# A change to a kernel

A Trainium2 kernel in raw Bass. Each change is traced through the code before it is run; then its result is given, and at the end why.

## The inputs

From the reference program:

~~~python
kernel_name = 'mk_decoder_preln_d1_seqx_r4_12dfd0'
~~~

The reference program's inputs, by name, type and shape:

~~~text
x: float32 [8, 256, 256]
ctx_1024: float32 [8, 256, 256]
mask_BxSxS2_bk1: bool [8, 256, 256]
L0_attn_W_K: float32 [16, 64, 256]
L0_attn_W_Q: float32 [16, 64, 256]
L0_attn_W_V: float32 [16, 64, 256]
L0_attn_W_O: float32 [256, 1024]
L0_xattn_wq: float32 [256, 256]
L0_xattn_bq: float32 [256]
L0_xattn_wk: float32 [256, 256]
L0_xattn_bk: float32 [256]
L0_xattn_wv: float32 [256, 256]
L0_xattn_bv: float32 [256]
L0_xattn_wo: float32 [256, 256]
L0_xattn_bo: float32 [256]
L0_ffn_router_w: float32 [8, 256]
L0_ffn_router_b: float32 [8]
L0_ffn_w1: float32 [8, 2048, 256]
L0_ffn_b1: float32 [8, 2048]
L0_ffn_w2: float32 [8, 256, 1024]
L0_ffn_b2: float32 [8, 256]
~~~

## The kernel

This version passes the check below. Parts that the changes do not touch are left out, as marked.

~~~python
from contextlib import ExitStack
import concourse.bass as bass
from concourse import mybir
F32 = mybir.dt.float32
BF16 = mybir.dt.bfloat16
I32 = mybir.dt.int32
U8 = mybir.dt.uint8
ALU = mybir.AluOpType
ACT = mybir.ActivationFunctionType
AX_X = mybir.AxisListType.X
P = 128
B, S, D = 8, 256, 256
T = S // P
KT = D // P
H, DH = 16, 64
PAIRS = H // 2
CDH = D // H
HPC = P // CDH
GROUP = 4
E, HID = 8, 1024
TOK = B * S
EPS = 1e-5
BIG = 1e30
XBIG = 1e20
REGION = TOK + P
NTILE = 2 * TOK // P + E - 1
NTAB = NTILE + 1
PAIRED = (NTILE - 3) // 2
L1_ORDER = (0, 2, 1, 3)
ROW = D + E + 1
U = 2 * H
S_RING, P_RING = 3, 8
T_RING = 4
QK_FILLS, FILLS = 8, 12
ROUTER_AT = {0: (0, 1), 1: (2,), 2: (3,), 7: (4, 5), 8: (6, 7), 9: (8, 9), 10: (10, 11), 11: (12, 13),
             12: (14, 15, 16), 14: (17, 18), 15: (19, 20), 16: (21, 22), 17: (23, 24), 18: (25, 26, 27)}
ROUTER_STEPS = 28
RSTD_AT, TURN_AT, EVAC_AT, LOGITS_AT, EXP_AT, RANK_AT = 0, 4, 4, 6, 13, 15
LAG_T, LAG_V = 4, 5
class Signal:
    def __init__(self, sem, per, off=0):
        self.sem, self.per, self.off = sem, per, off
    def at(self, b, n):
        return b * self.per + (n + self.off)
def build(nc, x, ctx_t, mask, wq, wk, wv, wo, cwq, cwk, cwv, cwo, cbq, cbk, cbv, cbo,
          rw, rb, w1, b1, w2, b2, out):
    stack = ExitStack()
    with stack:
        def sb(name, shape, dt=F32):
            return stack.enter_context(nc.sbuf_tensor(name, shape, dt))
        def sig(name, per, off=0):
            return Signal(stack.enter_context(nc.semaphore(name)), per, off)
        bank = [stack.enter_context(nc.psum_tensor(f"bank{i}", [P, 512], F32)) for i in range(8)]
        dispatched = nc.dram_tensor("dispatched", [E * REGION + P, ROW], F32).ap()
        w_qkv = sb("w_qkv", [P, 3, KT, H * DH])
        wo_sb = sb("wo_sb", [P, PAIRS, D])
        cw = sb("cw", [P, 4, KT, D])
        cbq_sb = sb("cbq_sb", [P, KT])
# ... lines 59 to 65 left out
        before = sb("before", [P, P], BF16)
# ... lines 67 to 72 left out
        x_in = sb("x_in", [P, T, D])
        x_norm = sb("x_norm", [P, T, D])
        x_norm_T = sb("x_norm_T", [P, KT, S])
        ctxT_in = sb("ctxT_in", [P, KT, S])
        mask_in = sb("mask_in", [P, T, S], U8)
        cmask = sb("cmask", [P, T, S])
        xn = sb("xn", [P, T, D])
        xnT = sb("xnT", [P, KT, S])
        q_pad = sb("q_pad", [P, PAIRS, 2, S])
        k_T = sb("k_T", [P, PAIRS, S])
        v_sb = sb("v_sb", [P, T, H * DH])
        z_T = sb("z_T", [P, PAIRS, S])
        x1 = sb("x1", [P, T, D])
        cq_T = sb("cq_T", [P, KT, S])
        cq_pad = sb("cq_pad", [P, KT, HPC, S])
# ... lines 88 to 163 left out
        xn_ready = [sig(f"xn{i}_ready", 1) for i in (1, 2, 3)]
# ... lines 165 to 167 left out
        q_evac = sig("q_evac", 8)
        kv_evac = sig("kv_evac", 8)
        scores_ready = sig("scores_ready", U)
        masked_ready = sig("masked_ready", U, 3)
# ... lines 172 to 178 left out
        o_evac = sig("o_evac", PAIRS + H // GROUP, 2)
        attn_out = sig("attn_out", 1)
        x1_done = sig("x1_done", 1)
# ... lines 182 to 208 left out
        table_chain = stack.enter_context(nc.semaphore("table_chain"))
# ... lines 210 to 227 left out
        NW = 15
        def evacs(u):
            return (u + 1) // 4, u + 1 - (u + 1) // 4
        def wait_evac(eng, b, u):
            if u % 4 == 3:
                eng.wait_ge(pt_evac_act.sem, pt_evac_act.at(b, evacs(u)[0]))
            else:
                eng.wait_ge(pt_evac_dve.sem, pt_evac_dve.at(b, evacs(u)[1]))
        def blocks(u):
            return 3 if u < H else 4
        def before_ring(u, ring):
            return u - ring + 1 if u % H >= ring else u - u % H
        def fill_bank(n):
            return bank[(n + 3) % 6] if n < QK_FILLS else bank[n - QK_FILLS]
        block = stack.enter_context(nc.Block())
        @block.sync
        def _(sp):
            sp.sem_inc(x2_free.sem, 1)
            sp.dma_start(x_norm[:], x[0]).then_inc(x_norm_loaded.sem, 16)
            for i, w in enumerate((wq, wk, wv)):
                sp.dma_start(w_qkv[:, i], w).then_inc(w_in.sem, 16)
            sp.dma_start(wo_sb[:], wo).then_inc(w_in.sem, 16)
            for i, w in enumerate((cwq, cwk, cwv, cwo)):
                sp.dma_start(cw[:, i], w).then_inc(w_in.sem, 16)
            sp.dma_start(cbq_sb[:], cbq).then_inc(w_in.sem, 16)
            sp.dma_start(cbk_sb[:], cbk).then_inc(w_in.sem, 16)
# ... lines 254 to 260 left out
            def load_w(e):
                slot = e % 2
                sp.dma_start(w1_ring[:, bass.ds(slot, 1), :], w1[bass.ds(e, 1)].rearrange("e p n -> p e n")).then_inc(w_loaded.sem, 16)
                sp.dma_start(w2_ring[:, bass.ds(slot, 1), :], w2[bass.ds(e, 1)].rearrange("e p n -> p e n")).then_inc(w_loaded.sem, 16)
                sp.dma_start(b2_ring[:, bass.ds(slot, 1), :],
                             b2[bass.ds(e, 1), :].rearrange("e n -> () e n").broadcast_to((P, 1, D))).then_inc(w_loaded.sem, 16)
            def load_b1(e):
                sp.dma_start(b1_ring[:, bass.ds(e % 2, 1), :],
                             b1[bass.ds(e, 1), :].rearrange("e n -> () e n").broadcast_to((P, 1, 2 * HID))).then_inc(b1_loaded.sem, 16)
            def came(e):
                sp.wait_ge(w_loaded.sem, w_loaded.at(e, 48))
                sp.sem_inc(passed.sem, 1)
                sp.wait_ge(b1_loaded.sem, b1_loaded.at(e, 16))
                sp.sem_inc(passed.sem, 1)
# ... lines 275 to 277 left out
            load_w(0)
            def batch(b, last=False):
                if not last:
                    sp.wait_ge(turned[0].sem, turned[0].at(b, 1))
                    sp.dma_start(x_norm[:], x[b + 1]).then_inc(x_norm_loaded.sem, 16)
                    sp.wait_ge(x1_done.sem, x1_done.at(b, 1))
                    sp.dma_start(x_in[:], x[b + 1]).then_inc(x_loaded.sem, 16)
                    sp.wait_ge(ckv_done.sem, ckv_done.at(b, 2))
                    sp.dma_start(ctxT_in[:], ctx_t[b + 1]).then_inc(ctx_loaded.sem, 16)
                sp.wait_ge(cq_evac.sem, cq_evac.at(b, 2))
                for h8 in range(HPC):
                    r = slice(h8 * CDH, (h8 + 1) * CDH)
                    sp.dma_start(cq_pad[r, :, h8, :], cq_T[r, :, :]).then_inc(cq_spread.sem, 16)
                if not last:
                    sp.wait_ge(cmask_ready.sem, cmask_ready.at(b, 1))
                    sp.dma_start(mask_in[:], mask[b + 1]).then_inc(mask_loaded.sem, 16)
                sp.wait_ge(x2_ready.sem, x2_ready.at(b, 1))
                sp.dma_start(out[bass.ds(b * S, S), :].rearrange("(t p) d -> p t d", p=P), x2[:]).then_inc(x2_stored.sem, 16)
                sp.wait_ge(x2_stored.sem, x2_stored.at(b, 16))
                sp.sem_inc(x2_free.sem, 1)
            with sp.Fori(0, B - 1) as b:
                batch(b)
            batch(B - 1, last=True)
            load_b1(0)
            came(0)
# ... lines 303 to 318 left out
        def _(pool):
# ... lines 320 to 352 left out
            def rsqrt(b, n):
                pool.wait_ge(var_ready[n - 1].sem, var_ready[n - 1].at(b, 1))
                g.tensor_tensor(rstd[:], ve[:], neg_half[:], ALU.pow).then_inc(rstd_ready[n - 1].sem, 1)
            def scatter(b):
                pool.wait_ge(rows_ready.sem, rows_ready.at(b, 1))
                pool.wait_ge(slots_ready.sem, slots_ready.at(b, 1))
                pool.sem_inc(passed.sem, 1)
                for k in range(2):
                    for t in range(T):
                        g.indirect_dma_start(dispatched[:, :], bass.IndirectOffsetOnAxis(ap=slot_i[:, k, t:t + 1], axis=0),
                                             rows[:, t, :], None).then_inc(scattered.sem, 16)
            def batch(b, first=False, last=False):
                for h in range(H):
                    k = h % P_RING
                    pool.wait_ge(recip_ready.sem, recip_ready.at(b, h + 1))
                    for t, cols in enumerate((slice(0, P), slice(P, 3 * P))):
                        ins = g.tensor_tensor(prob[:, k, cols], prob[:, k, cols],
                                              recip[:, k, t:t + 1].broadcast_to((P, (t + 1) * P)), ALU.mult)
                    ins.then_inc(norm_ready.sem, 1)
                    if h == RSTD_AT and not first:
                        rsqrt(b - 1, 3)
                if not last:
                    rsqrt(b + 1, 1)
                if not first:
                    scatter(b - 1)
                rsqrt(b, 2)
                pool.wait_ge(xn_ready[1].sem, xn_ready[1].at(b, 1))
                for t in range(T):
                    ins = g.tensor_tensor(x1[:, t], x1[:, t], cbo_sb[:], ALU.add)
                ins.then_inc(x1b_done.sem, 1)
                pool.wait_ge(mask_loaded.sem, mask_loaded.at(b, 16))
                pool.sem_inc(passed.sem, 1)
                g.tensor_scalar(cmask[:], mask_in[:], XBIG, None, ALU.mult).then_inc(cmask_ready.sem, 1)
                if not first:
                    pool.wait_ge(scattered.sem, scattered.at(b - 1, 64))
                    pool.sem_inc(rows_free.sem, 1)
# ... lines 389 to 397 left out
            def copy_tail(i, c):
                pool.wait_ge(xe_loaded[c % 2].sem, xe_loaded[c % 2].at(i, 16 * (c // 2 + 1)))
                g.tensor_copy(tails[:, bass.ds(i * 2 + c, 1), :].rearrange("p o n -> p (o n)").bitcast(I32),
                              xe[c % 2][:, D:ROW].bitcast(I32)).then_inc(tail_copied.sem, 1)
            def add_out(j, p, first=False):
                if not first:
                    pool.wait_ge(added.sem, added.at(j, 0))
                    pool.sem_inc(passed.sem, 1)
                pool.wait_ge(tail_copied.sem, tail_copied.at(j, 1))
                g.tensor_copy(ids[:], tails[:, bass.ds(j, 1), E:E + 1].rearrange("p o n -> p (o n)").bitcast(I32)).then_inc(ids_ready.sem, 1)
                pool.wait_ge(y2_ready.sem, y2_ready.at(j, 1))
                pool.sem_inc(passed.sem, 1)
                pool.wait_ge(ids_ready.sem, ids_ready.at(j, 1))
                pool.sem_inc(passed.sem, 1)
                g.indirect_dma_start(out[:, :], bass.IndirectOffsetOnAxis(ap=ids[:], axis=0),
                                     y2[p], None, compute_op=ALU.add).then_inc(added.sem, 16)
# ... lines 414 to 426 left out
        def _(act):
            a = nc.scalar
            act.sem_inc(o_evac.sem, 2)
            act.sem_inc(pt_evac_act.sem, 4)
            act.wait_ge(w_in.sem, 16 * NW)
            act.wait_ge(consts.sem, 21)
            def evac_xnT(b, n, src):
                act.wait_ge(turned[n - 1].sem, turned[n - 1].at(b, 1))
                dst = x_norm_T if n == 1 else xnT
                a.copy(dst[:].rearrange("p k s -> p (k s)"), src[:]).then_inc(xnT_ready[n - 1].sem, 1)
            def evac_q(b, f):
                act.wait_ge(fill_done.sem, fill_done.at(b, 2 * f + 1))
                src = fill_bank(2 * f)[:].rearrange("p (c s) -> p c s", c=2)
                for par in range(2):
                    r = slice(64 * par, 64 * par + 64)
                    a.mul(q_pad[r, 2 * f:2 * f + 2, par, :], src[r], -float(DH) ** -0.5).then_inc(q_evac.sem, 1)
            def exps(b, u):
                k = u % H % P_RING
                act.wait_ge(masked_ready.sem, masked_ready.at(b, u + 1))
                w = P if u < H else S
                for t in range(T):
                    lo = t * w
                    hi = lo + w if u >= H else (t + 1) * (t + 2) // 2 * P
                    pr = prob[:, k, lo:hi]
                    if u < H:
                        ins = a.activation(pr, pr, ACT.Exp, bias=nmax[:, k, t:t + 1], scale=-1.0,
                                           accum_out=psum_[:, k, t:t + 1])
                    else:
                        ins = a.activation(pr, pr, ACT.Exp, bias=nmax[:, k, t:t + 1], scale=-1.0)
                ins.then_inc(exp_ready.sem, 1)
            def evac_pt(b, u):
                n = blocks(u) * P
                act.wait_ge(pt_ready.sem, pt_ready.at(b, u + 1))
                act.wait_ge(pv_done.sem, pv_done.at(b, before_ring(u, T_RING)))
                a.copy(prob_T[:, u % H % T_RING, 0:n], bank[4 + u % 2][:, 0:n]).then_inc(pt_evac_act.sem, 1)
            def heads(b, u0, router=False):
                for s in range(u0, u0 + H + LAG_V + 1):
                    if s < u0 + H:
                        exps(b, s)
                    if router and s == EVAC_AT:
                        evac_xnT(b - 1, 3, bank[3])
                    if router and s == EXP_AT:
                        exp_difference(b - 1)
                    u = s - LAG_T
                    if u0 <= u < u0 + H and u % 4 == 3:
                        evac_pt(b, u)
                    u = s - LAG_V - 1
                    if u >= u0 and u0 < H and u % 2 == 1:
                        act.wait_ge(pv_done.sem, pv_done.at(b, u + 1))
                        j = u // 2
                        a.copy(z_T[:, j], bank[6 + j % 2][:, 0:S]).then_inc(o_evac.sem, 1)
                    if u >= u0 and u0 >= H and u % GROUP == GROUP - 1:
                        act.wait_ge(pv_done.sem, pv_done.at(b, u + 1))
                        j = PAIRS + (u - H) // GROUP
                        a.copy(o_T[:, j - PAIRS], bank[6 + j % 2][:, 0:S]).then_inc(o_evac.sem, 1)
            def exp_difference(b):
                act.wait_ge(d_ready.sem, d_ready.at(b, 1))
                a.activation(e2[:], v2[:], ACT.Exp).then_inc(e2_ready.sem, 1)
            def batch(b, first=False, last=False):
                heads(b, 0, router=not first)
                for m in range(KT):
                    act.wait_ge(ckv_done.sem, ckv_done.at(b, 1))
                    a.activation(ck_T[:, m], bank[1][:, m * S:(m + 1) * S], ACT.Identity,
                                 bias=cbk_sb[:, m:m + 1]).then_inc(ck_evac.sem, 1)
                if not last:
                    evac_xnT(b + 1, 1, bank[7])
                    evac_q(b + 1, 0)
                evac_xnT(b, 2, bank[6])
                if not last:
                    for f in range(1, 4):
                        evac_q(b + 1, f)
                heads(b, H)
                evac_xnT(b, 4, bank[7])
            evac_xnT(0, 1, bank[7])
            for f in range(4):
                evac_q(0, f)
            batch(0, first=True)
            with act.Fori(1, B - 1) as b:
                batch(b)
            batch(B - 1, last=True)
            evac_xnT(B - 1, 3, bank[3])
            exp_difference(B - 1)
            act.wait_ge(tables.sem, 2)
# ... lines 510 to 514 left out
            def load_tile(i, c):
                j, p = i * 2 + c, c % 2
                r = act.value_load(tile_row[0:1, bass.ds(j, 1)], min_val=0, max_val=E * REGION)
                act.dma_start(xe[p], dispatched[bass.ds(r, P), :]).then_inc(xe_loaded[p].sem, 16)
            def front(j, p):
                act.wait_ge(xt_ready.sem, xt_ready.at(j, 1))
                act.wait_ge(l1_ready.sem, l1_ready.at(j, -4))
                a.copy(xe_T[p], bank[6][:, 0:KT * P]).then_inc(xt_evac.sem, 1)
            def silu(j, p, half):
                act.wait_ge(hb_ready.sem, hb_ready.at(j, 2 * half + 1))
                act.wait_ge(hid_ready.sem, hid_ready.at(j, -2 + half + 1))
                cols = slice(half * 512, (half + 1) * 512)
                a.activation(hsil[:, cols], hb[p][:, cols], ACT.Silu).then_inc(sil_ready.sem, 1)
            def back(j):
                act.wait_ge(tile_done.sem, tile_done.at(j, 0))
                for c in range(2):
                    act.wait_ge(ht_ready.sem, ht_ready.at(j, c + 1))
                    a.copy(hid_T[:, c * 512:(c + 1) * 512], bank[4 + c][:]).then_inc(ht_evac.sem, 1)
            def scale_y(j, p):
                e = act.value_load(tile_e[0:1, bass.ds(j, 1)], min_val=0, max_val=E - 1)
                act.wait_ge(y1_ready.sem, y1_ready.at(j, 1))
                act.wait_ge(tail_copied.sem, tail_copied.at(j, 1))
                act.wait_ge(ids_ready.sem, ids_ready.at(j, 0))
                w = x_norm_T[:].rearrange("p a b -> p (a b)")[:, bass.ds(j * (E + 1) + e, 1)]
                a.mul(y2[p], y1, w).then_inc(y2_ready.sem, 1)
            def step(i, c, next_=True, load=True):
                j, p = i * 2 + c, c % 2
                back(j - 1)
                silu(j, p, 0)
                if next_:
                    front(j + 1, 1 - p)
                silu(j, p, 1)
                if load:
                    act.wait_ge(tail_copied.sem, tail_copied.at(j, 2))
                    load_tile(i, c + 3)
                scale_y(j - 1, 1 - p)
# ... lines 551 to 569 left out
        def _(dve):
# ... lines 571 to 577 left out
            def stats(b, n, src):
                for t in range(T):
                    ins = v.bn_stats(st[:, t], src[:, t])
                ins.then_inc(ln_chain[n - 1].sem, 1)
            def aggregate(b, n):
                dve.wait_ge(ln_chain[n - 1].sem, ln_chain[n - 1].at(b, 1))
                dve.sem_inc(passed.sem, 1)
                for t in range(T):
                    ins = v.bn_aggr(mv[:, t], st[:, t])
                ins.then_inc(ln_chain[n - 1].sem, 1)
            def variance(b, n):
                dve.wait_ge(ln_chain[n - 1].sem, ln_chain[n - 1].at(b, 2))
                v.tensor_scalar(ve[:], mv[:, :, 1], EPS, None, ALU.add).then_inc(var_ready[n - 1].sem, 1)
            def normalise(b, n, src, dst):
                dve.wait_ge(rstd_ready[n - 1].sem, rstd_ready[n - 1].at(b, 1))
                for t in range(T):
                    ins = v.tensor_scalar(dst[:, t, 0:D], src[:, t], mv[:, t, 0:1], rstd[:, t:t + 1],
                                          ALU.subtract, ALU.mult)
                ins.then_inc(xn_ready[n - 1].sem, 1)
            def norm(b, n, src, dst):
                stats(b, n, src)
                aggregate(b, n)
                variance(b, n)
                normalise(b, n, src, dst)
            def evac_k(b, f):
                dve.wait_ge(fill_done.sem, fill_done.at(b, 2 * f + 2))
                v.tensor_copy(k_T[:, 2 * f:2 * f + 2].rearrange("p c s -> p (c s)"),
                              fill_bank(2 * f + 1)[:]).then_inc(kv_evac.sem, 1)
            def evac_v(b, f):
                t, half = divmod(f, 2)
                dve.wait_ge(fill_done.sem, fill_done.at(b, QK_FILLS + f + 1))
                v.tensor_copy(v_sb[:, t, half * 512:(half + 1) * 512], fill_bank(QK_FILLS + f)[:]).then_inc(kv_evac.sem, 1)
            def mask_max(b, u):
                k = u % H % P_RING
                dve.wait_ge(pt_ready.sem, pt_ready.at(b, before_ring(u, P_RING)))
                dve.wait_ge(scores_ready.sem, scores_ready.at(b, u + 1))
                dve.sem_inc(passed.sem, 1)
                for t in range(T):
                    if u < H:
                        cols, m = (slice(0, P), slice(P, 3 * P))[t], causal
                        ma = m[:, cols]
                    else:
                        cols = slice(t * S, (t + 1) * S)
                        ma = cmask[:, t]
                    ins = v.tensor_tensor_reduce(prob[:, k, cols], bank[u % H % S_RING][:, cols], ma, 1.0, 3e38,
                                                 ALU.add, ALU.min, nmax[:, k, t:t + 1])
                ins.then_inc(masked_ready.sem, 1)
            def spread(c):
                return c[:].rearrange("p (t e) -> p t e", e=1).broadcast_to((P, T, E))
            def router(b, k):
                rc = router_chain
                ranks = bank[3][:, 2 * E * T:4 * E * T].rearrange("p (a t e) -> p a t e", a=2, t=T)
# ... lines 630 to 646 left out
                elif k == 5:
                    v.tensor_reduce(v1[:], lg[:], AX_X, ALU.max).then_inc(rc.sem, 1)
                elif k == 6:
                    v.tensor_tensor(eq[:], lg[:], spread(v1), ALU.is_equal).then_inc(rc.sem, 1)
                elif k == 7:
                    v.tensor_tensor(eq[:], eq[:], rev[:], ALU.mult).then_inc(rc.sem, 1)
                elif k == 8:
                    v.tensor_reduce(mi[:], eq[:], AX_X, ALU.max).then_inc(rc.sem, 1)
                elif k == 9:
                    v.tensor_tensor(oh1[:], rev[:], spread(mi), ALU.is_equal).then_inc(rc.sem, 1)
                elif k == 10:
                    v.scalar_tensor_tensor(lg2[:], oh1[:], -3e38, lg[:], ALU.mult, ALU.add).then_inc(rc.sem, 1)
                elif k == 11:
                    v.tensor_reduce(v2[:], lg2[:], AX_X, ALU.max).then_inc(rc.sem, 1)
                elif k == 12:
                    v.tensor_tensor(eq[:], lg2[:], spread(v2), ALU.is_equal).then_inc(rc.sem, 1)
                elif k == 13:
                    v.tensor_tensor(eq[:], eq[:], rev[:], ALU.mult).then_inc(rc.sem, 1)
                elif k == 14:
                    v.tensor_reduce(mi[:], eq[:], AX_X, ALU.max).then_inc(rc.sem, 1)
                elif k == 15:
                    v.tensor_tensor(oh2[:], rev[:], spread(mi), ALU.is_equal).then_inc(rc.sem, 1)
# ... lines 669 to 693 left out
                elif k == 24:
                    v.tensor_tensor(run[:], ranks[:, 1, 1], run[:], ALU.add).then_inc(rank_used.sem, 1)
                    v.tensor_tensor(rank[:], rank[:], region0[:], ALU.add).then_inc(rc.sem, 1)
                elif k == 25:
                    v.tensor_tensor(wa[:], oh1[:], rank[:], ALU.mult)
                    v.tensor_tensor(eq[:], oh2[:], rank[:], ALU.mult).then_inc(rc.sem, 1)
                elif k == 26:
                    v.tensor_reduce(slotf[:, 0], wa[:], AX_X, ALU.add)
                    v.tensor_reduce(slotf[:, 1], eq[:], AX_X, ALU.add).then_inc(rc.sem, 1)
                elif k == 27:
                    v.tensor_copy(slot_i[:], slotf[:]).then_inc(slots_ready.sem, 1)
                    dve.sem_inc(rc.sem, 1)
            def heads(b, u0, with_router=False):
                for s in range(u0, u0 + H + LAG_T):
                    steps = ROUTER_AT.get(s, ()) if with_router else ()
                    if s < u0 + H:
                        mask_max(b, s)
                    for k in steps[:1]:
                        router(b - 1, k)
                    h = s - 1
                    if u0 == 0 and 0 <= h < H:
                        k = h % H % P_RING
                        dve.wait_ge(exp_ready.sem, exp_ready.at(b, h + 1))
                        v.reciprocal(recip[:, k], psum_[:, k]).then_inc(recip_ready.sem, 1)
                    u = s - LAG_T
                    if u0 <= u < u0 + H and u % 4 != 3:
                        n = blocks(u) * P
                        dve.wait_ge(pt_ready.sem, pt_ready.at(b, u + 1))
                        dve.wait_ge(pv_done.sem, pv_done.at(b, before_ring(u, T_RING)))
                        v.tensor_copy(prob_T[:, u % H % T_RING, 0:n], bank[4 + u % 2][:, 0:n]).then_inc(pt_evac_dve.sem, 1)
                    for k in steps[1:]:
                        router(b - 1, k)
            def batch(b, first=False, last=False):
                heads(b, 0, with_router=not first)
                if not last:
                    dve.wait_ge(x_norm_loaded.sem, x_norm_loaded.at(b + 1, 16))
                    dve.sem_inc(passed.sem, 1)
                    norm(b + 1, 1, x_norm, x_norm)
                dve.wait_ge(x_loaded.sem, x_loaded.at(b, 16))
                dve.wait_ge(attn_out.sem, attn_out.at(b, 1))
                v.tensor_tensor(x1[:].rearrange("p t d -> p (t d)"), bank[7][:],
                                x_in[:].rearrange("p t d -> p (t d)"), ALU.add).then_inc(x1_done.sem, 1)
                dve.wait_ge(x1_done.sem, x1_done.at(b, 1))
                dve.sem_inc(passed.sem, 1)
                norm(b, 2, x1, xn)
                dve.wait_ge(ckv_done.sem, ckv_done.at(b, 2))
                for t in range(T):
                    v.tensor_tensor(cv_sb[:, t, :, 0:CDH],
                                    bank[2][:, t * D:(t + 1) * D].rearrange("p (h c) -> p h c", c=CDH),
                                    cbv_sb[:].rearrange("p (h c) -> p h c", c=CDH), ALU.add).then_inc(cv_evac.sem, 1)
                if not last:
                    evac_k(b + 1, 0)
                dve.wait_ge(cq_done.sem, cq_done.at(b, 1))
                for m in range(KT):
                    v.tensor_scalar(cq_T[:, m], bank[0][:, m * S:(m + 1) * S], cbq_sb[:, m:m + 1],
                                    -float(CDH) ** -0.5, ALU.add, ALU.mult).then_inc(cq_evac.sem, 1)
                if not last:
                    for f in range(1, 4):
                        evac_k(b + 1, f)
                dve.wait_ge(cmask_ready.sem, cmask_ready.at(b, 1))
                heads(b, H)
                for t in range(T):
                    dve.wait_ge(ctx_tr.sem, ctx_tr.at(b, t + 1))
                    o = bank[4 + t][:].rearrange("p (h c) -> p h c", c=32)
                    v.reciprocal(crec[:, t], o[:, :, CDH]).then_inc(crec_ready.sem, 1)
                for t in range(T):
                    dve.wait_ge(crec_ready.sem, crec_ready.at(b, t + 1))
                    o = bank[4 + t][:].rearrange("p (h c) -> p h c", c=32)
                    rc = crec[:, t].rearrange("p (h c) -> p h c", c=1).broadcast_to((P, H, CDH))
                    ins = v.tensor_tensor(ctx_sb[:, t], o[:, :, 0:CDH], rc, ALU.mult)
                ins.then_inc(ctx_ready.sem, 1)
                if not last:
                    for f in range(4):
                        evac_v(b + 1, f)
                dve.wait_ge(cx_out.sem, cx_out.at(b, 1))
                dve.wait_ge(x1b_done.sem, x1b_done.at(b, 1))
                dve.wait_ge(x2_free.sem, x2_free.at(b, 0))
                v.tensor_tensor(x2[:].rearrange("p t d -> p (t d)"), bank[6][:],
                                x1[:].rearrange("p t d -> p (t d)"), ALU.add).then_inc(x2_ready.sem, 1)
                dve.wait_ge(x2_ready.sem, x2_ready.at(b, 1))
                dve.sem_inc(passed.sem, 1)
            dve.wait_ge(x_norm_loaded.sem, x_norm_loaded.at(0, 16))
            norm(0, 1, x_norm, x_norm)
            for f in range(4):
                evac_k(0, f)
            for f in range(4):
                evac_v(0, f)
            batch(0, first=True)
            with dve.Fori(1, B - 1) as b:
                batch(b)
            batch(B - 1, last=True)
            for k in range(ROUTER_STEPS):
                router(B - 1, k)
            table_steps = iter(range(1, 32))
            def step(ins):
                ins.then_inc(table_chain, 1)
                dve.wait_ge(table_chain, next(table_steps))
            dve.wait_ge(rank_used.sem, rank_used.at(B - 1, 1))
# ... lines 792 to 836 left out
            def bias_y(j):
                slot = dve.value_load(tile_slot[0:1, bass.ds(j, 1)], min_val=0, max_val=1)
                dve.wait_ge(tile_done.sem, tile_done.at(j, 1))
                dve.wait_ge(y2_ready.sem, y2_ready.at(j, 0))
                v.tensor_tensor(y1, bank[7][:, 0:D], b2_ring[:, bass.ds(slot, 1), :].rearrange("p o n -> p (o n)"),
                                ALU.add).then_inc(y1_ready.sem, 1)
# ... lines 843 to 850 left out
        def _(pe):
            t_ = nc.tensor
            pe.sem_inc(pt_ready.sem, P_RING)
            pe.sem_inc(pv_done.sem, T_RING)
            pe.sem_inc(tile_done.sem, 1)
            pe.wait_ge(w_in.sem, 16 * NW)
            pe.wait_ge(consts.sem, 21)
            def turn(b, n, src, dst):
                for k in range(KT):
                    for t in range(T):
                        ins = t_.transpose(dst[:, k * S + t * P:k * S + (t + 1) * P], src[:, t, k * P:(k + 1) * P], ident[:])
                ins.then_inc(turned[n - 1].sem, 1)
            def fill(b, n):
                if n >= 6:
                    o = {6: 0, 7: 1, 8: 3, 9: 4, 10: 5, 11: 6}[n]
                    if o % 2 == 0:
                        pe.wait_ge(q_evac.sem, q_evac.at(b, o + 2))
                    else:
                        pe.wait_ge(kv_evac.sem, kv_evac.at(b, (o + 1) // 2))
                bk = fill_bank(n)
                if n < QK_FILLS:
                    f, which = n // 2, n % 2
                    for c in range(2):
                        for k in range(KT):
                            ins = t_.matmul(bk[:, c * S:(c + 1) * S], w_qkv[:, which, k, (2 * f + c) * P:(2 * f + c + 1) * P],
                                            x_norm_T[:, k, :], start=k == 0, stop=k == KT - 1)
                else:
                    t, half = divmod(n - QK_FILLS, 2)
                    for k in range(KT):
                        ins = t_.matmul(bk[:], x_norm_T[:, k, t * P:(t + 1) * P], w_qkv[:, 2, k, half * 512:(half + 1) * 512],
                                        start=k == 0, stop=k == KT - 1)
                ins.then_inc(fill_done.sem, 1)
            def scores(b, u):
                bk = bank[u % H % S_RING]
                pe.wait_ge(masked_ready.sem, masked_ready.at(b, before_ring(u, S_RING)))
                if u < H:
                    m, par = divmod(u, 2)
                    t_.matmul(bk[:, 0:P], q_pad[:, m, par, 0:P], k_T[:, m, 0:P], start=True, stop=True)
                    t_.matmul(bk[:, P:3 * P], q_pad[:, m, par, P:S], k_T[:, m, :], start=True, stop=True).then_inc(scores_ready.sem, 1)
                else:
                    m, h8 = divmod(u - H, HPC)
                    for t in range(T):
                        ins = t_.matmul(bk[:, t * S:(t + 1) * S], cq_pad[:, m, h8, t * P:(t + 1) * P], ck_T[:, m, :], start=True, stop=True)
                    ins.then_inc(scores_ready.sem, 1)
            def probs_T(b, u):
                wait_evac(pe, b, u - 2)
                if u < H:
                    pe.wait_ge(norm_ready.sem, norm_ready.at(b, u + 1))
                else:
                    pe.wait_ge(exp_ready.sem, exp_ready.at(b, u + 1))
                for c in range(blocks(u)):
                    to = c if u < H else (c % 2) * 2 + c // 2
                    ins = t_.transpose(bank[4 + u % 2][:, to * P:(to + 1) * P], prob[:, u % H % P_RING, c * P:(c + 1) * P], ident[:])
                ins.then_inc(pt_ready.sem, 1)
            def times_v(b, u):
                wait_evac(pe, b, u - 1)
                wait_evac(pe, b, u)
                pT = [prob_T[:, h % H % T_RING] for h in (u - 1, u)]
                if u < H:
                    j = u // 2
                    pe.wait_ge(o_evac.sem, o_evac.at(b, j - 1))
                    o = [bank[6 + j % 2][64 * i:64 * i + 64] for i in range(2)]
                    for i, h in enumerate((u - 1, u)):
                        t_.matmul(o[i][:, 0:S], v_sb[:, 0, h * DH:(h + 1) * DH], pT[i][:, 0:S], start=True, stop=False)
                    for i, h in enumerate((u - 1, u)):
                        ins = t_.matmul(o[i][:, P:S], v_sb[:, 1, h * DH:(h + 1) * DH], pT[i][:, S:S + P], start=False, stop=True)
                else:
                    h = u - 1 - H
                    j, c = PAIRS + h // GROUP, h % GROUP
                    if c == 0:
                        pe.wait_ge(o_evac.sem, o_evac.at(b, j - 1))
                    o = [bank[6 + j % 2][32 * (c + i):32 * (c + i) + 32] for i in range(2)]
                    for k in range(T):
                        for i in range(2):
                            ins = t_.matmul(o[i][:, 0:S], cv_sb[:, k, h + i, :], pT[i][:, k * S:(k + 1) * S], start=k == 0, stop=k == T - 1)
                ins.then_inc(pv_done.sem, 2)
            def router_turn(b):
                pe.wait_ge(xn_ready[2].sem, xn_ready[2].at(b, 1))
                turn(b, 3, rows[:, :, 0:D], bank[3])
            def router_logits(b):
                pe.wait_ge(xnT_ready[2].sem, xnT_ready[2].at(b, 1))
                for t in range(T):
                    for k in range(KT):
                        ins = t_.matmul(bank[3][:, t * E:(t + 1) * E], xnT[:, k, t * P:(t + 1) * P], rw_sb[:, k, :],
                                        start=k == 0, stop=k == KT - 1)
                ins.then_inc(logits.sem, 1)
            def router_rank(b):
                pe.wait_ge(hot_ready.sem, hot_ready.at(b, 1))
                hot2 = hot[:].rearrange("p t e -> p (t e)")
                t_.matmul(bank[3][:, 2 * T * E:3 * T * E], before[:], hot2, start=True, stop=True)
                t_.matmul(bank[3][:, 3 * T * E:4 * T * E], ones[:], hot2, start=True, stop=True).then_inc(rank_ready.sem, 1)
            def heads(b, u0, router=False):
                for s in range(u0, u0 + H + LAG_V):
                    if s < u0 + H:
                        scores(b, s)
                    if router and s == TURN_AT:
                        router_turn(b - 1)
                    if router and s == LOGITS_AT:
                        router_logits(b - 1)
                    if router and s == RANK_AT:
                        router_rank(b - 1)
                    if u0 <= s - LAG_T < u0 + H:
                        probs_T(b, s - LAG_T)
                    if u0 <= s - LAG_V < u0 + H and (s - LAG_V) % 2 == 1:
                        times_v(b, s - LAG_V)
            def batch(b, first=False, last=False):
                pe.wait_ge(kv_evac.sem, kv_evac.at(b, 8))
                pe.wait_ge(x2_ready.sem, x2_ready.at(b, 0))
                heads(b, 0, router=not first)
                pe.wait_ge(o_evac.sem, o_evac.at(b, PAIRS))
                for t in range(T):
                    for m in range(PAIRS):
                        ins = t_.matmul(bank[7][:, t * D:(t + 1) * D], z_T[:, m, t * P:(t + 1) * P], wo_sb[:, m, :],
                                        start=m == 0, stop=m == PAIRS - 1)
                ins.then_inc(attn_out.sem, 1)
                pe.wait_ge(ctx_loaded.sem, ctx_loaded.at(b, 16))
                for m in range(KT):
                    for k in range(KT):
                        ins = t_.matmul(bank[1][:, m * S:(m + 1) * S], cw[:, 1, k, m * P:(m + 1) * P], ctxT_in[:, k, :],
                                        start=k == 0, stop=k == KT - 1)
                ins.then_inc(ckv_done.sem, 1)
                for t in range(T):
                    for k in range(KT):
                        ins = t_.matmul(bank[2][:, t * D:(t + 1) * D], ctxT_in[:, k, t * P:(t + 1) * P], cw[:, 2, k, :],
                                        start=k == 0, stop=k == KT - 1)
                ins.then_inc(ckv_done.sem, 1)
                if not last:
                    pe.wait_ge(xn_ready[0].sem, xn_ready[0].at(b + 1, 1))
                    pe.wait_ge(x1_done.sem, x1_done.at(b, 1))
                    turn(b + 1, 1, x_norm, bank[7])
                    pe.wait_ge(xnT_ready[0].sem, xnT_ready[0].at(b + 1, 1))
                    pe.wait_ge(rank_used.sem, rank_used.at(b, 0))
                    fill(b + 1, 0)
                pe.wait_ge(xn_ready[1].sem, xn_ready[1].at(b, 1))
                turn(b, 2, xn, bank[6])
                if not last:
                    fill(b + 1, 1)
                pe.wait_ge(xnT_ready[1].sem, xnT_ready[1].at(b, 1))
                for m in range(KT):
                    for k in range(KT):
                        ins = t_.matmul(bank[0][:, m * S:(m + 1) * S], cw[:, 0, k, m * P:(m + 1) * P], xnT[:, k, :],
                                        start=k == 0, stop=k == KT - 1)
                ins.then_inc(cq_done.sem, 1)
                if not last:
                    fill(b + 1, 2)
                pe.wait_ge(cq_evac.sem, cq_evac.at(b, 2))
                pe.wait_ge(ck_evac.sem, ck_evac.at(b, 2))
                pe.wait_ge(cv_evac.sem, cv_evac.at(b, 2))
                if not last:
                    for n in range(3, QK_FILLS):
                        fill(b + 1, n)
                    pe.wait_ge(q_evac.sem, q_evac.at(b + 1, 8))
                    pe.wait_ge(kv_evac.sem, kv_evac.at(b + 1, 4))
                pe.wait_ge(cq_spread.sem, cq_spread.at(b, 16 * HPC))
                heads(b, H)
                pe.wait_ge(o_evac.sem, o_evac.at(b, PAIRS + H // GROUP))
                for t in range(T):
                    for g in range(H // GROUP):
                        ins = t_.transpose(bank[4 + t][:, g * P:(g + 1) * P], o_T[:, g, t * P:(t + 1) * P], ident[:])
                    ins.then_inc(ctx_tr.sem, 1)
                if not last:
                    pe.wait_ge(masked_ready.sem, masked_ready.at(b, U))
                    fill(b + 1, 8)
                    fill(b + 1, 9)
                pe.wait_ge(ctx_ready.sem, ctx_ready.at(b, 1))
                turn(b, 4, ctx_sb[:].rearrange("p t h c -> p t (h c)"), bank[7])
                if not last:
                    fill(b + 1, 10)
                    fill(b + 1, 11)
                pe.wait_ge(xnT_ready[3].sem, xnT_ready[3].at(b, 1))
                for t in range(T):
                    for k in range(KT):
                        ins = t_.matmul(bank[6][:, t * D:(t + 1) * D], xnT[:, k, t * P:(t + 1) * P], cw[:, 3, k, :],
                                        start=k == 0, stop=k == KT - 1)
                ins.then_inc(cx_out.sem, 1)
            pe.wait_ge(xn_ready[0].sem, xn_ready[0].at(0, 1))
            turn(0, 1, x_norm, bank[7])
            pe.wait_ge(xnT_ready[0].sem, xnT_ready[0].at(0, 1))
            for n in range(FILLS):
                fill(0, n)
            batch(0, first=True)
            with pe.Fori(1, B - 1) as b:
                batch(b)
            batch(B - 1, last=True)
            router_turn(B - 1)
            router_logits(B - 1)
            router_rank(B - 1)
            pe.sem_inc(l1_ready.sem, 8)
            pe.sem_inc(ht_ready.sem, 4)
            pe.wait_ge(tables.sem, 2)
            def turn_x(i, c):
                j, p = i * 2 + c, c % 2
                pe.wait_ge(xe_loaded[p].sem, xe_loaded[p].at(i, 16 * (c // 2 + 1)))
                pe.wait_ge(xt_evac.sem, xt_evac.at(j, 0))
                for k in range(KT):
                    ins = t_.transpose(bank[6][:, k * P:(k + 1) * P], xe[p][:, k * P:(k + 1) * P], ident[:])
                ins.then_inc(xt_ready.sem, 1)
            def layer1(j, p, slot, n):
                c = L1_ORDER[n]
                pe.wait_ge(hb_ready.sem, hb_ready.at(j, -4 + n + 1))
                for k in range(KT):
                    ins = t_.matmul(bank[c][:], xe_T[p][:, k * P:(k + 1) * P],
                                    w1_ring[:, bass.ds(slot, 1), k * 2 * HID + c * 512:k * 2 * HID + (c + 1) * 512].rearrange("p o n -> p (o n)"),
                                    start=k == 0, stop=k == KT - 1)
                ins.then_inc(l1_ready.sem, 1)
            def turn_h(j, p):
                for c in range(2):
                    pe.wait_ge(hid_ready.sem, hid_ready.at(j, c + 1))
                    pe.wait_ge(ht_evac.sem, ht_evac.at(j, -2 + c + 1))
                    for q in range(4):
                        k = 4 * c + q
                        ins = t_.transpose(bank[4 + c][:, q * P:(q + 1) * P], hid[p][:, k * P:(k + 1) * P], ident[:])
                    ins.then_inc(ht_ready.sem, 1)
            def layer2(j):
                slot = pe.value_load(tile_slot[0:1, bass.ds(j, 1)], min_val=0, max_val=1)
                pe.wait_ge(y1_ready.sem, y1_ready.at(j, 0))
                for k in range(8):
                    if k % 4 == 0:
                        pe.wait_ge(ht_evac.sem, ht_evac.at(j, k // 4 + 1))
                    ins = t_.matmul(bank[7][:, 0:D], hid_T[:, k * P:(k + 1) * P],
                                    w2_ring[:, bass.ds(slot, 1), k * D:(k + 1) * D].rearrange("p o n -> p (o n)"),
                                    start=k == 0, stop=k == 7)
                ins.then_inc(tile_done.sem, 1)
# ... lines 1074 to 1098 left out
def kernel(**inputs):
# ... lines 1100 to 1104 left out
    def by_rows(w, lead=()):
        *_, r, n = w.shape
        w = w.reshape(*w.shape[:-2], r // 128, 128, n)
        return _np.ascontiguousarray(_np.swapaxes(w, -3, -2))
# ... lines 1109 to 1132 left out
    args = [nc.dram_tensor(f"in_{n}_dram", v.shape, _mybir.dt.from_np(v.dtype), kind="ExternalInput").ap()
            for n, v in arrays.items()]
    out = nc.dram_tensor("out_0_dram", (TOK + P, D), F32, kind="ExternalOutput").ap()
# ... lines 1136 to 1139 left out
~~~

## The check

Each version is built for the chip and then run in the instruction-level simulator with its race detector on. The run must end, and the outputs must be finite and agree with the reference within bounds. A version can fail by a data race, a semaphore race, a deadlock, NaN or inf, wrong values, a read of memory that it has not written, or a refusal by the build. The simulator fills memory that was never written with NaN and refuses most reads of bytes that still belong to an earlier tile.

## Change 1, to the kernel above

~~~diff
--- before.py
+++ after.py
@@ -32,11 +32,12 @@
 S_RING, P_RING = 3, 8
 T_RING = 4
 QK_FILLS, FILLS = 8, 12
+FILL_BANK = (3, 4, 5, 0, 1, 2, 3, 5, 0, 1, 3, 5)
 ROUTER_AT = {0: (0, 1), 1: (2,), 2: (3,), 7: (4, 5), 8: (6, 7), 9: (8, 9), 10: (10, 11), 11: (12, 13),
              12: (14, 15, 16), 14: (17, 18), 15: (19, 20), 16: (21, 22), 17: (23, 24), 18: (25, 26, 27)}
 ROUTER_STEPS = 28
 RSTD_AT, TURN_AT, EVAC_AT, LOGITS_AT, EXP_AT, RANK_AT = 0, 4, 4, 6, 13, 15
-LAG_T, LAG_V = 4, 5
+LAG_T, LAG_V = 3, 5
 class Signal:
     def __init__(self, sem, per, off=0):
         self.sem, self.per, self.off = sem, per, off
@@ -238,7 +239,7 @@
         def before_ring(u, ring):
             return u - ring + 1 if u % H >= ring else u - u % H
         def fill_bank(n):
-            return bank[(n + 3) % 6] if n < QK_FILLS else bank[n - QK_FILLS]
+            return bank[FILL_BANK[n]]
         block = stack.enter_context(nc.Block())
         @block.sync
         def _(sp):
@@ -484,14 +485,15 @@
                 a.activation(e2[:], v2[:], ACT.Exp).then_inc(e2_ready.sem, 1)
             def batch(b, first=False, last=False):
                 heads(b, 0, router=not first)
+                if not last:
+                    evac_xnT(b + 1, 1, bank[6])
                 for m in range(KT):
                     act.wait_ge(ckv_done.sem, ckv_done.at(b, 1))
                     a.activation(ck_T[:, m], bank[1][:, m * S:(m + 1) * S], ACT.Identity,
                                  bias=cbk_sb[:, m:m + 1]).then_inc(ck_evac.sem, 1)
                 if not last:
-                    evac_xnT(b + 1, 1, bank[7])
                     evac_q(b + 1, 0)
-                evac_xnT(b, 2, bank[6])
+                evac_xnT(b, 2, bank[7])
                 if not last:
                     for f in range(1, 4):
                         evac_q(b + 1, f)
@@ -703,11 +705,15 @@
                 elif k == 27:
                     v.tensor_copy(slot_i[:], slotf[:]).then_inc(slots_ready.sem, 1)
                     dve.sem_inc(rc.sem, 1)
-            def heads(b, u0, with_router=False):
+            def heads(b, u0, with_router=False, last=False):
                 for s in range(u0, u0 + H + LAG_T):
                     steps = ROUTER_AT.get(s, ()) if with_router else ()
                     if s < u0 + H:
                         mask_max(b, s)
+                    if s == 2:
+                        evac_v(b, 3)
+                    if s == H + 2 and not last:
+                        evac_k(b + 1, 3)
                     for k in steps[:1]:
                         router(b - 1, k)
                     h = s - 1
@@ -731,7 +737,7 @@
                     norm(b + 1, 1, x_norm, x_norm)
                 dve.wait_ge(x_loaded.sem, x_loaded.at(b, 16))
                 dve.wait_ge(attn_out.sem, attn_out.at(b, 1))
-                v.tensor_tensor(x1[:].rearrange("p t d -> p (t d)"), bank[7][:],
+                v.tensor_tensor(x1[:].rearrange("p t d -> p (t d)"), bank[0][:],
                                 x_in[:].rearrange("p t d -> p (t d)"), ALU.add).then_inc(x1_done.sem, 1)
                 dve.wait_ge(x1_done.sem, x1_done.at(b, 1))
                 dve.sem_inc(passed.sem, 1)
@@ -748,10 +754,12 @@
                     v.tensor_scalar(cq_T[:, m], bank[0][:, m * S:(m + 1) * S], cbq_sb[:, m:m + 1],
                                     -float(CDH) ** -0.5, ALU.add, ALU.mult).then_inc(cq_evac.sem, 1)
                 if not last:
-                    for f in range(1, 4):
+                    for f in range(1, 3):
                         evac_k(b + 1, f)
                 dve.wait_ge(cmask_ready.sem, cmask_ready.at(b, 1))
-                heads(b, H)
+                heads(b, H, last=last)
+                if not last:
+                    evac_v(b + 1, 0)
                 for t in range(T):
                     dve.wait_ge(ctx_tr.sem, ctx_tr.at(b, t + 1))
                     o = bank[4 + t][:].rearrange("p (h c) -> p h c", c=32)
@@ -763,8 +771,8 @@
                     ins = v.tensor_tensor(ctx_sb[:, t], o[:, :, 0:CDH], rc, ALU.mult)
                 ins.then_inc(ctx_ready.sem, 1)
                 if not last:
-                    for f in range(4):
-                        evac_v(b + 1, f)
+                    evac_v(b + 1, 1)
+                    evac_v(b + 1, 2)
                 dve.wait_ge(cx_out.sem, cx_out.at(b, 1))
                 dve.wait_ge(x1b_done.sem, x1b_done.at(b, 1))
                 dve.wait_ge(x2_free.sem, x2_free.at(b, 0))
@@ -776,7 +784,7 @@
             norm(0, 1, x_norm, x_norm)
             for f in range(4):
                 evac_k(0, f)
-            for f in range(4):
+            for f in range(3):
                 evac_v(0, f)
             batch(0, first=True)
             with dve.Fori(1, B - 1) as b:
@@ -862,7 +870,7 @@
                 ins.then_inc(turned[n - 1].sem, 1)
             def fill(b, n):
                 if n >= 6:
-                    o = {6: 0, 7: 1, 8: 3, 9: 4, 10: 5, 11: 6}[n]
+                    o = max(m for m in range(n) if FILL_BANK[m] == FILL_BANK[n])
                     if o % 2 == 0:
                         pe.wait_ge(q_evac.sem, q_evac.at(b, o + 2))
                     else:
@@ -939,10 +947,18 @@
                 hot2 = hot[:].rearrange("p t e -> p (t e)")
                 t_.matmul(bank[3][:, 2 * T * E:3 * T * E], before[:], hot2, start=True, stop=True)
                 t_.matmul(bank[3][:, 3 * T * E:4 * T * E], ones[:], hot2, start=True, stop=True).then_inc(rank_ready.sem, 1)
-            def heads(b, u0, router=False):
+            def heads(b, u0, router=False, last=False):
                 for s in range(u0, u0 + H + LAG_V):
                     if s < u0 + H:
                         scores(b, s)
+                    if s == 1:
+                        fill(b, 11)
+                    if s == H + 1 and not last:
+                        fill(b + 1, 7)
+                    if s == LAG_T:
+                        pe.wait_ge(kv_evac.sem, kv_evac.at(b, 8))
+                    if s == H + LAG_T and not last:
+                        pe.wait_ge(kv_evac.sem, kv_evac.at(b + 1, 4))
                     if router and s == TURN_AT:
                         router_turn(b - 1)
                     if router and s == LOGITS_AT:
@@ -954,15 +970,20 @@
                     if u0 <= s - LAG_V < u0 + H and (s - LAG_V) % 2 == 1:
                         times_v(b, s - LAG_V)
             def batch(b, first=False, last=False):
-                pe.wait_ge(kv_evac.sem, kv_evac.at(b, 8))
+                pe.wait_ge(q_evac.sem, q_evac.at(b, 8))
+                pe.wait_ge(kv_evac.sem, kv_evac.at(b, 6))
                 pe.wait_ge(x2_ready.sem, x2_ready.at(b, 0))
                 heads(b, 0, router=not first)
-                pe.wait_ge(o_evac.sem, o_evac.at(b, PAIRS))
                 for t in range(T):
                     for m in range(PAIRS):
-                        ins = t_.matmul(bank[7][:, t * D:(t + 1) * D], z_T[:, m, t * P:(t + 1) * P], wo_sb[:, m, :],
+                        if t == 0 and m % (PAIRS - 1) == 0:
+                            pe.wait_ge(o_evac.sem, o_evac.at(b, PAIRS - 1 if m == 0 else PAIRS))
+                        ins = t_.matmul(bank[0][:, t * D:(t + 1) * D], z_T[:, m, t * P:(t + 1) * P], wo_sb[:, m, :],
                                         start=m == 0, stop=m == PAIRS - 1)
                 ins.then_inc(attn_out.sem, 1)
+                if not last:
+                    pe.wait_ge(xn_ready[0].sem, xn_ready[0].at(b + 1, 1))
+                    turn(b + 1, 1, x_norm, bank[6])
                 pe.wait_ge(ctx_loaded.sem, ctx_loaded.at(b, 16))
                 for m in range(KT):
                     for k in range(KT):
@@ -975,14 +996,11 @@
                                         start=k == 0, stop=k == KT - 1)
                 ins.then_inc(ckv_done.sem, 1)
                 if not last:
-                    pe.wait_ge(xn_ready[0].sem, xn_ready[0].at(b + 1, 1))
-                    pe.wait_ge(x1_done.sem, x1_done.at(b, 1))
-                    turn(b + 1, 1, x_norm, bank[7])
                     pe.wait_ge(xnT_ready[0].sem, xnT_ready[0].at(b + 1, 1))
                     pe.wait_ge(rank_used.sem, rank_used.at(b, 0))
                     fill(b + 1, 0)
                 pe.wait_ge(xn_ready[1].sem, xn_ready[1].at(b, 1))
-                turn(b, 2, xn, bank[6])
+                turn(b, 2, xn, bank[7])
                 if not last:
                     fill(b + 1, 1)
                 pe.wait_ge(xnT_ready[1].sem, xnT_ready[1].at(b, 1))
@@ -997,26 +1015,26 @@
                 pe.wait_ge(ck_evac.sem, ck_evac.at(b, 2))
                 pe.wait_ge(cv_evac.sem, cv_evac.at(b, 2))
                 if not last:
-                    for n in range(3, QK_FILLS):
+                    for n in range(3, 7):
                         fill(b + 1, n)
-                    pe.wait_ge(q_evac.sem, q_evac.at(b + 1, 8))
-                    pe.wait_ge(kv_evac.sem, kv_evac.at(b + 1, 4))
+                    pe.wait_ge(q_evac.sem, q_evac.at(b + 1, 6))
+                    pe.wait_ge(kv_evac.sem, kv_evac.at(b + 1, 3))
                 pe.wait_ge(cq_spread.sem, cq_spread.at(b, 16 * HPC))
-                heads(b, H)
+                heads(b, H, last=last)
+                if not last:
+                    pe.wait_ge(masked_ready.sem, masked_ready.at(b, U))
+                    fill(b + 1, 8)
                 pe.wait_ge(o_evac.sem, o_evac.at(b, PAIRS + H // GROUP))
                 for t in range(T):
                     for g in range(H // GROUP):
                         ins = t_.transpose(bank[4 + t][:, g * P:(g + 1) * P], o_T[:, g, t * P:(t + 1) * P], ident[:])
                     ins.then_inc(ctx_tr.sem, 1)
                 if not last:
-                    pe.wait_ge(masked_ready.sem, masked_ready.at(b, U))
-                    fill(b + 1, 8)
                     fill(b + 1, 9)
                 pe.wait_ge(ctx_ready.sem, ctx_ready.at(b, 1))
                 turn(b, 4, ctx_sb[:].rearrange("p t h c -> p t (h c)"), bank[7])
                 if not last:
                     fill(b + 1, 10)
-                    fill(b + 1, 11)
                 pe.wait_ge(xnT_ready[3].sem, xnT_ready[3].at(b, 1))
                 for t in range(T):
                     for k in range(KT):
@@ -1026,7 +1044,7 @@
             pe.wait_ge(xn_ready[0].sem, xn_ready[0].at(0, 1))
             turn(0, 1, x_norm, bank[7])
             pe.wait_ge(xnT_ready[0].sem, xnT_ready[0].at(0, 1))
-            for n in range(FILLS):
+            for n in range(FILLS - 1):
                 fill(0, n)
             batch(0, first=True)
             with pe.Fori(1, B - 1) as b:
~~~

### Trace

1. The diff, hunk by hunk.
 - `FILL_BANK` replaces the formula. Fills 0..7 go to banks 3,4,5,0,1,2,3,5 and fills 8..11 to 0,1,3,5. `LAG_T` goes from 4 to 3.
 - Scalar `batch`: `evac_xnT(b+1,1)` moves ahead of the ck evacuation and reads bank 6; `evac_xnT(b,2)` reads bank 7.
 - Vector `heads`: `evac_v(b,3)` at s=2, `evac_k(b+1,3)` at s=H+2. x1 is read from bank 0. `evac_v(b+1,0)` comes before crec, and 1 and 2 after it. The prologue does three `evac_v`.
 - Tensor `fill`: `o` is computed. `heads` issues fill 11 at s=1 and fill 7 at s=H+1, with kv waits at s=LAG_T.
 - Tensor `batch`: new waits, attn_out in bank 0, turn 1 in bank 6, turn 2 in bank 7, fills 8 to 10 rearranged.

2. Bank reuse inside `fill`. The values of `o` are: n=6 (bank 3) 0; n=7 (bank 5) 2; n=8 (bank 0) 3; n=9 (bank 1) 4; n=10 (bank 3) 6; n=11 (bank 5) 7. For even `o` the wait is `q_evac.at(b,o+2)`: o=0 gives 2, o=2 gives 4, o=4 gives 6, o=6 gives 8, two increments per `evac_q`. For odd `o`, `(o+1)//2` gives 2 for o=3 and 4 for o=7. Evacuations on Vector run k0,k1,k2,k3,v0..v3, so these counts name the right one. The formula closes.

3. Does the kv_evac order stay k0,k1,k2,k3,v0,v1,v2,v3 per batch? `batch(b)` does k0,k1,k2 of b+1, k3 in the cross heads at s=18, v0 after those heads, v1 and v2 later, then v3 in `heads(b+1,0)` at s=2. In the prologue: k0..k3, v0..v2. That is 8 per batch, in order, each waiting on its own `fill_done` count: k3 on 8, v0 on 9, v3 on 12. Tensor fill order is 0..6, 7, 8, 9, 10, 11. The counts agree.

4. Is bank 5 safe for fill 11 at s=1 of the self heads? Bank 5 takes `probs_T` for odd u, and the first is u=1 at s=4; u=0 goes to bank 4 at s=3. The wait `kv_evac.at(b,8)` at s=3 comes before both. Before fill 11, bank 5 held the ctx transposes of the previous batch, read by Vector before `ctx_ready`, which Tensor awaited before turn 4. Those are on Tensor ahead of fill 11. In batch 0, the prior holder is fill 7, covered by `o`=7.

5. Bank 5 for fill 7 at s=17: the last self user is u=15 `probs_T`, whose evacuation (u%4==3, Scalar) is awaited by `times_v(15)`. Fill 2 also used bank 5; `q_evac.at(b+1,4)` covers it. The cross u=17 transposes at s=20, after the wait at s=19 for kv_evac 4. x_norm_T holds b+1 data from `evac_xnT(b+1,1)` until the next batch's turn, and fill 11 reads it at s=1 of the next batch, before that batch's `evac_xnT(b+2,1)`, which waits on a later Tensor turn. This closes.

6. Are the banks of the remaining fills free? Fill 6 to bank 3: not used in cross heads. Fill 10 to bank 3 waits q_evac 8, i.e. `evac_q(b+1,3)`, reading `fill_bank(6)`. Router work on bank 3 of batch b begins at s=4 of the next self heads; fill 10's reader `evac_v(b+1,2)` is kv count 7. The batch entry waits kv 6 and then s=3 waits kv 8, before TURN_AT=4. At s=3 the wait is placed before `router_turn`. Closed.

7. Scores banks 0,1,2 at the self start. Fill 8 (bank 0, v0) is kv 5 and fill 9 (bank 1, v1) is kv 6, both under the entry wait of 6. Bank 2 held fill 5, read by k2, kv 3. For the cross heads, banks 0..2 were fills 3,4,5: k1 is kv 2, q2 is q 6, k2 is kv 3. The waits q 6 and kv 3 stand before `heads(b,H)`. cq in bank 0 was awaited by `cq_evac`. `scores(H..)` reads ck_T, awaited.

 Are q_pad and k_T of b+1 written while self heads of b still read them? `evac_q(b+1,0)` waits for a fill of b+1 that follows the self heads on Tensor, so no. k3 and q3 are written in the cross stage, which does not read them. The entry wait q 8 and kv 6 covers their use in the next self heads.

8. Is v_sb's slot v3 (t=1, half 1) read before written? `times_v` starts at s=6, after kv 8 at s=3. Its prior readers finished in the previous batch's heads. v0 is written after Vector's cross heads and fill 8, after self heads. Closed.

9. attn_out in bank 0 at the end of the self heads: bank 0 last held scores for u=15 (15%3=0). `mask_max(15)` must have read it. Tensor ran `probs_T(15)` after `norm_ready.at(b,16)`, which follows recip, exp and masked_ready 16, so the read is ordered. ckv in bank 1: u=13 is likewise done. The reader of bank 0 is x1 on Vector; the next writer is cq, after `xn_ready[1]`, which follows x1_done. The prologue fill 8 in bank 0 precedes the heads. Closed.

10. Turn 1 into bank 6 and turn 2 into bank 7. Bank 6 held z for even j, the last being j=6; bank 7 held j=7. o_evac has offset 2: `at(b,PAIRS-1)` means Scalar finished j=0..6 and `PAIRS` all eight. The attn matmuls wait for `PAIRS` at m=7 of t=0, before turn 1. z_T[:,0..6] is ready at the first wait. Bank 7 for turn 2 is free too. The bank 6 reader `evac_xnT(b+1,1)` and bank 7 reader `evac_xnT(b,2)` finish before `xnT_ready` waits, which precede the cross `times_v` writes: first `j`=8 uses bank 6, j=9 bank 7. Turn 4 into bank 7 follows `o_evac` PAIRS+4. cx_out in bank 6 likewise, and x2 waits protect it at batch entry via `x2_ready.at(b,0)`. Does x_norm_T get overwritten early? The earliest b+1 Scalar write waits turned[0] of b+1, after fill 11 of b on Tensor. Matmuls complete in program order, so this is ordered.

11. Could the moved evac deadlock? Tensor: attn_out, wait xn_ready[0](b+1), turn, ckv. Vector runs norm(b+1,1) before awaiting attn_out. It needs rstd from Pool, `rsqrt(b+1,1)` after its multiplies for the 16 heads, independent of attn. Scalar's `evac_xnT(b+1,1)` waits only on the turn. ve/rstd order is unchanged. x_norm reload waits `turned[0].at(b,1)`, already earlier. ctx_loaded is independent. Closed.

12. LAG_T=3 on every engine. Tensor at s: `scores(s)`, then `probs_T(s-3)`, which waits norm(s-3), needing scores(s-3) only. Vector's heads run to s=H+2 and evacuate u=s-3. At s=2 `evac_v(b,3)` waits fill 11, issued at Tensor s=1, whose waits (kv 4) are old. At s=H+2 `evac_k(b+1,3)` waits fill 7, issued at s=17; q 4 comes from Scalar before its heads. The `with_router` schedule reaches s=18 and `range(0,19)` ends at 18, so step (25,26,27) still runs.

13. Router timing with the lag: Tensor's turn at s=4, logits at 6, rank at 15. Vector step 24 at s=17 needs rank_ready; Tensor s=15 needs hot_ready, whose step lies in the hidden 16..23. These indices are unmoved. Tensor at s=15 now awaits norm(12), but `router_rank` precedes it. Vector at s=14 runs `prob_T` of u=11 as Scalar's (skip), at s=15 u=12 by waiting `probs_T(12)`, issued at Tensor s=15 after `router_rank`. If hot_ready comes from a `steps[1:]` at s=15 (steps 19, 20), Vector at s=15 would await pt of u=12 first, and Tensor would sit on hot_ready: a cycle. In the old code u=11 was Scalar's and u=12 fell at s=16. hot's step is in the left-out lines; step 15 makes oh2, so hot = oh1+oh2 is naturally step 16, at s=12. Step 22 or 21 at s=16 would have blocked the old code too. Steps 17, 18 at s=14 are harmless; only step 20 matters, and it is unlikely.

14. Scalar and bank checks of the lag. Scalar `heads`: at s it runs exps(s), then `evac_xnT(b-1,3,bank[3])` at s=4, needing Tensor's s=4 router turn, which follows `scores(4)` and `kv_evac 8`. That needs Vector s=2, which needs only `mask_max` 0..2. `evac_pt(u)` at s=u+3 waits `pv_done` four heads back.
 `times_v` at u=s-5 waits evacuations of u; Vector s=u+3 is earlier. `probs_T(u)` waits evac(u-2), and prob_T ring slot u%4 waits `before_ring(u,4)`=u-3: for u=4, pv_done 1 beyond offset 4, which `times_v(1)` raises at Tensor s=6. Vector s=7 evacuates u=4, Tensor s=7 transposes u=4. Vector u=5, s=8, needs pv≥2. Vector u=6, s=9, needs pv≥3, given by `times_v(3)` at Tensor s=8. Scalar u=7, s=10, needs pv≥4, already. No cycle: Tensor s=9 `probs_T(6)` waits evac(4). Scalar at s=10 runs `evac_pt(7)` before the z evacuation of u=s-6=4 (even, none); z for u=1 is at s=7. `times_v(5)`, j=2, s=10, waits o_evac of j=0: fine.

15. Scores ring and `mask_max` waits at P_RING: `pt_ready` for u=8 needs `probs_T(0)`, earlier now. The cross start at u=16: Tensor's `probs_T(16)` waits evac of u=14, done. Fill 7 into bank 5 at s=17 and `evac_k` at Vector s=18 precede `probs_T(17)` at s=20 after the kv 4 wait at s=19. Tensor's last-batch path skips fills 7 to 11, with `evac_k` guarded by `last`; `s == 2` never holds in cross heads. v3 of the last batch is filled in its self heads. Fill 8 after `heads(b,H)` to bank 0 waits masked U; `evac_v(b+1,0)` on Vector follows `mask_max` of all. Fill 9, bank 1, waits q 6. Closed.

16. The semaphore side: added waits use existing monotone counters with single producers: q_evac from Scalar, kv_evac from Vector. The Tensor removed `x1_done` wait guarded bank 7 and is moot. Router's bank 3 for fill 0 still waits `rank_used.at(b,0)`; fill 0 of b+1 comes after router(b-1). The riskiest access is fill 11 into bank 5 against the self transposes, closed by the `kv_evac.at(b, 8)` wait at s=LAG_T. The open remainder is the hidden hot step. The forecast is a pass.

Verdict before the run: it passes the check (chance of passing: 83 in 100).

### Result

The version deadlocked.

~~~text
DeadlockException: Deadlock detected!
simulate(): machine quiescent with 25 timeline(s) still parked — deadlock:
  Core 0: PE waits for ACT, ACT waits for PE.
  The program has branches, so an instruction said to be still to come may never run.
  Core 0: PE is stuck at I-3638 (Matmult, kernel.py:883): q_evac (Sem128) is 8 and must be >= 12. ACT I-803 (Activation, kernel.py:443) would add 1, but comes 7 instructions after I-790, where ACT is stuck; 15 more instructions would add to it.
  Core 0: ACT is stuck at I-790 (EventSemaphore, just before kernel.py:462): pt_ready (Sem1
~~~

## Trying a fix

The message parks PE at `q_evac` 8 of 12. With 8 per batch, 12 is `q_evac.at(1, 4)`, the wait of `fill(1, 7)`, whose `o` is 2. Batch 0's self heads run `s` to `H + LAG_V - 1` = 20, so the added `s == H + 1` holds there at 17, before `fill(1, 0)`. ACT, parked at `pt_ready` (text cut there), needs a later transpose from PE before reaching `evac_q(1, 0)`: a cycle. Step 15 missed this. `H + LAG_T` = 19 on PE and `H + 2` = 18 in Vector's self heads match too, and self calls leave `last` False. All three tests need `u0 == H`; guarding them keeps fill 7 inside the cross heads, as intended. Tests at 1, 2 and `LAG_T` cannot match when `s` starts at 16.

~~~diff
--- before.py
+++ after.py
@@ -713,5 +713,5 @@
                     if s == 2:
                         evac_v(b, 3)
-                    if s == H + 2 and not last:
+                    if u0 == H and s == H + 2 and not last:
                         evac_k(b + 1, 3)
                     for k in steps[:1]:
@@ -954,9 +954,9 @@
                     if s == 1:
                         fill(b, 11)
-                    if s == H + 1 and not last:
+                    if u0 == H and s == H + 1 and not last:
                         fill(b + 1, 7)
                     if s == LAG_T:
                         pe.wait_ge(kv_evac.sem, kv_evac.at(b, 8))
-                    if s == H + LAG_T and not last:
+                    if u0 == H and s == H + LAG_T and not last:
                         pe.wait_ge(kv_evac.sem, kv_evac.at(b + 1, 4))
                     if router and s == TURN_AT:
~~~

Fill 7, its evacuation and the wait for four `kv_evac` counts then occur once per batch, in the cross heads, after fills 0 to 6. Eight evacuations per batch remain in the order k0 to k3, v0 to v3, and the last batch issues no fill for a batch beyond it. The guards add no instruction. Remaining risks are an ordering fault hidden by the deadlock, the router lines left out, and buffers shared with the expert stage. Chance of passing: 88 in 100.

The patched version passed the check.

The pass confirms that confining the three tests to the cross call removes the deadlock; it proves no guard alone, and the patched version was not run on a chip. The patch cures the fault and keeps every intended part of the change. The forecast's "once per batch, in the cross heads" is false for batch 0, whose fill 7 is in the prologue's `range(FILLS - 1)`.

## Why change 1 failed

By the code, a test on `s` alone holds in every call whose range contains that value, the lag tail included. Before the change, fill 7 stood in `range(3, QK_FILLS)` in `batch`, outside `heads` and under that function's own `last`, so no self call could issue it. A chip would hang too: the Trainium skill's page on debugging hangs lists unsatisfiable semaphore waits as a cause (not run).

The trace in hindsight. Step 15 is where it went wrong. It checked that `s == 2` never holds in the cross heads, but never the reverse, whether 17, 18 and 19 occur in the self call. Steps 2, 3, 5, 7 and 12 rest on the same assumption; step 7 has k3 written in the cross stage alone, but the self call would write it too, at `s` 18.

Step 12 itself stated that `range(0,19)` ends at 18, and that is `H + 2`. The tensor range was not written out.

Step 15 is also false in saying the last batch skips fill 7: the self call never passes `last`, so the guard is open there. Step 3's eight evacuations per batch fails too, since the self call would add another `evac_k(b + 1, 3)`. Step 16's pass does not follow. Step 13's doubt about the `hot` step was not the cause, and the patched version passed with the router schedule untouched. Its statement that router step 21 at `s` 16 would have blocked the old code is false, and so is "only step 20 matters": 21 is in `steps[:1]`, ahead of the old code's wait for u=12, while with the new lag that wait comes at `s` 15, before 21.

Two smaller claims are false without being the cause. Step 12's "needing scores(s-3) only" leaves out `scores(s-2)`: on Vector the reciprocal of head s-3 follows `mask_max` of s-2. Step 14's "needs only `mask_max` 0..2" leaves out fill 11, the reciprocal of head 0 and router steps 0 to 2. Tensor issues `scores(s-2)` and fill 11 before the waits that need them.

Substituting H=16 and the lags into both self ranges would have shown the three matches.

To carry over. When work is inserted at a fixed step number in a loop function called with several start values, list the range of every call, including its lag tail, and check that the test holds only in the intended call and that default arguments do not open its guard.
